# Earlier G projection, G copy and second xH copy within each group's step schedule, and a reordered start of the sync engine's loads

A Trainium2 kernel in raw Bass, reviewed for correctness before it was run.

## The reference

~~~python
import numpy as np
import jax
import jax.numpy as jnp
def _softmax(x, axis=-1):
    return jax.nn.softmax(x, axis=axis)
def _gelu(x):
    return jax.nn.gelu(x, approximate=True)
def _silu(x):
    return jax.nn.silu(x)
def _sigmoid(x):
    return jax.nn.sigmoid(x)
def _layernorm(x, axis=-1, eps=1e-05):
    m = jnp.mean(x, axis=axis, keepdims=True)
    v = jnp.var(x, axis=axis, keepdims=True)
    return (x - m) / jnp.sqrt(v + eps)
def _scatter_add(tgt, idx, src, axis=0):
    return tgt.at[idx].add(src)
def _segment_sum(src, seg, n):
    return jax.ops.segment_sum(src, seg, n)
kernel_name = 'mk_dlrm_tower_d1_rec_r8_0ed058'
def setup_inputs(seed: int=0):
    np.random.seed(seed)
    _w = jnp.asarray
    def _rec_inputs():
        import jax
        import jax.numpy as jnp
        _tk = jax.random.key(seed)
        dense_ctx = jax.random.normal(jax.random.fold_in(_tk, 190), (1024, 16), jnp.float32)
        ids = jnp.stack([jax.random.randint(jax.random.fold_in(_tk, 200 + f), (1024,), 0, v, jnp.int32) for f, v in enumerate([12500, 1000, 1250, 1000, 12500, 12500, 12500, 1000, 1000, 12500, 1250, 1250, 1000, 1000, 1000, 125000, 125000, 1000, 1250, 1000, 1000, 125000, 125000, 1250, 12500, 1000, 1000, 12500, 12500, 1250, 1250, 12500, 1250, 12500, 125000, 1250, 12500, 125000, 125000, 125000])], axis=1)
        tbl_0 = 0.05 * jax.random.normal(jax.random.fold_in(_tk, 500 + 0), (12500, 16), jnp.float32)
        tbl_1 = 0.05 * jax.random.normal(jax.random.fold_in(_tk, 500 + 1), (1000, 16), jnp.float32)
        tbl_2 = 0.05 * jax.random.normal(jax.random.fold_in(_tk, 500 + 2), (1250, 16), jnp.float32)
        tbl_3 = 0.05 * jax.random.normal(jax.random.fold_in(_tk, 500 + 3), (1000, 16), jnp.float32)
        tbl_4 = 0.05 * jax.random.normal(jax.random.fold_in(_tk, 500 + 4), (12500, 16), jnp.float32)
        tbl_5 = 0.05 * jax.random.normal(jax.random.fold_in(_tk, 500 + 5), (12500, 16), jnp.float32)
        tbl_6 = 0.05 * jax.random.normal(jax.random.fold_in(_tk, 500 + 6), (12500, 16), jnp.float32)
        tbl_7 = 0.05 * jax.random.normal(jax.random.fold_in(_tk, 500 + 7), (1000, 16), jnp.float32)
        tbl_8 = 0.05 * jax.random.normal(jax.random.fold_in(_tk, 500 + 8), (1000, 16), jnp.float32)
        tbl_9 = 0.05 * jax.random.normal(jax.random.fold_in(_tk, 500 + 9), (12500, 16), jnp.float32)
        tbl_10 = 0.05 * jax.random.normal(jax.random.fold_in(_tk, 500 + 10), (1250, 16), jnp.float32)
        tbl_11 = 0.05 * jax.random.normal(jax.random.fold_in(_tk, 500 + 11), (1250, 16), jnp.float32)
        tbl_12 = 0.05 * jax.random.normal(jax.random.fold_in(_tk, 500 + 12), (1000, 16), jnp.float32)
        tbl_13 = 0.05 * jax.random.normal(jax.random.fold_in(_tk, 500 + 13), (1000, 16), jnp.float32)
        tbl_14 = 0.05 * jax.random.normal(jax.random.fold_in(_tk, 500 + 14), (1000, 16), jnp.float32)
        tbl_15 = 0.05 * jax.random.normal(jax.random.fold_in(_tk, 500 + 15), (125000, 16), jnp.float32)
        tbl_16 = 0.05 * jax.random.normal(jax.random.fold_in(_tk, 500 + 16), (125000, 16), jnp.float32)
        tbl_17 = 0.05 * jax.random.normal(jax.random.fold_in(_tk, 500 + 17), (1000, 16), jnp.float32)
        tbl_18 = 0.05 * jax.random.normal(jax.random.fold_in(_tk, 500 + 18), (1250, 16), jnp.float32)
        tbl_19 = 0.05 * jax.random.normal(jax.random.fold_in(_tk, 500 + 19), (1000, 16), jnp.float32)
        tbl_20 = 0.05 * jax.random.normal(jax.random.fold_in(_tk, 500 + 20), (1000, 16), jnp.float32)
        tbl_21 = 0.05 * jax.random.normal(jax.random.fold_in(_tk, 500 + 21), (125000, 16), jnp.float32)
        tbl_22 = 0.05 * jax.random.normal(jax.random.fold_in(_tk, 500 + 22), (125000, 16), jnp.float32)
        tbl_23 = 0.05 * jax.random.normal(jax.random.fold_in(_tk, 500 + 23), (1250, 16), jnp.float32)
        tbl_24 = 0.05 * jax.random.normal(jax.random.fold_in(_tk, 500 + 24), (12500, 16), jnp.float32)
        tbl_25 = 0.05 * jax.random.normal(jax.random.fold_in(_tk, 500 + 25), (1000, 16), jnp.float32)
        tbl_26 = 0.05 * jax.random.normal(jax.random.fold_in(_tk, 500 + 26), (1000, 16), jnp.float32)
        tbl_27 = 0.05 * jax.random.normal(jax.random.fold_in(_tk, 500 + 27), (12500, 16), jnp.float32)
        tbl_28 = 0.05 * jax.random.normal(jax.random.fold_in(_tk, 500 + 28), (12500, 16), jnp.float32)
        tbl_29 = 0.05 * jax.random.normal(jax.random.fold_in(_tk, 500 + 29), (1250, 16), jnp.float32)
        tbl_30 = 0.05 * jax.random.normal(jax.random.fold_in(_tk, 500 + 30), (1250, 16), jnp.float32)
        tbl_31 = 0.05 * jax.random.normal(jax.random.fold_in(_tk, 500 + 31), (12500, 16), jnp.float32)
        tbl_32 = 0.05 * jax.random.normal(jax.random.fold_in(_tk, 500 + 32), (1250, 16), jnp.float32)
        tbl_33 = 0.05 * jax.random.normal(jax.random.fold_in(_tk, 500 + 33), (12500, 16), jnp.float32)
        tbl_34 = 0.05 * jax.random.normal(jax.random.fold_in(_tk, 500 + 34), (125000, 16), jnp.float32)
        tbl_35 = 0.05 * jax.random.normal(jax.random.fold_in(_tk, 500 + 35), (1250, 16), jnp.float32)
        tbl_36 = 0.05 * jax.random.normal(jax.random.fold_in(_tk, 500 + 36), (12500, 16), jnp.float32)
        tbl_37 = 0.05 * jax.random.normal(jax.random.fold_in(_tk, 500 + 37), (125000, 16), jnp.float32)
        tbl_38 = 0.05 * jax.random.normal(jax.random.fold_in(_tk, 500 + 38), (125000, 16), jnp.float32)
        tbl_39 = 0.05 * jax.random.normal(jax.random.fold_in(_tk, 500 + 39), (125000, 16), jnp.float32)
        _rk = jax.random.fold_in(_tk, 7)
        W_top1 = 0.05 * jax.random.normal(jax.random.fold_in(_tk, 801), (400, 512), jnp.float32)
        W_top2 = 0.0441942 * jax.random.normal(jax.random.fold_in(_tk, 802), (512, 256), jnp.float32)
        W_top3 = 0.0625 * jax.random.normal(jax.random.fold_in(_tk, 803), (256, 1), jnp.float32)
        b_top1 = jnp.zeros((512,), jnp.float32)
        b_top2 = jnp.zeros((256,), jnp.float32)
        return (dense_ctx, ids, tbl_0, tbl_1, tbl_2, tbl_3, tbl_4, tbl_5, tbl_6, tbl_7, tbl_8, tbl_9, tbl_10, tbl_11, tbl_12, tbl_13, tbl_14, tbl_15, tbl_16, tbl_17, tbl_18, tbl_19, tbl_20, tbl_21, tbl_22, tbl_23, tbl_24, tbl_25, tbl_26, tbl_27, tbl_28, tbl_29, tbl_30, tbl_31, tbl_32, tbl_33, tbl_34, tbl_35, tbl_36, tbl_37, tbl_38, tbl_39, W_top1, b_top1, W_top2, b_top2, W_top3)
    dense_ctx, ids, tbl_0, tbl_1, tbl_2, tbl_3, tbl_4, tbl_5, tbl_6, tbl_7, tbl_8, tbl_9, tbl_10, tbl_11, tbl_12, tbl_13, tbl_14, tbl_15, tbl_16, tbl_17, tbl_18, tbl_19, tbl_20, tbl_21, tbl_22, tbl_23, tbl_24, tbl_25, tbl_26, tbl_27, tbl_28, tbl_29, tbl_30, tbl_31, tbl_32, tbl_33, tbl_34, tbl_35, tbl_36, tbl_37, tbl_38, tbl_39, W_top1, b_top1, W_top2, b_top2, W_top3 = _rec_inputs()
    def _L0_rec_setup():
        import jax, jax.numpy as jnp
        import numpy as np
        B, M, D = (512, 40, 16)
        DIMS = [128, 128, 128]
        key = jax.random.key(seed)
        k_x, k0, k1, k2 = jax.random.split(key, 4)
        scale = lambda fan_in: (2.0 / fan_in) ** 0.5
        x0 = jax.random.normal(k_x, (B, M, D), dtype=jnp.float32)
        kern0 = jax.random.normal(k0, (DIMS[0], M, M), dtype=jnp.float32) * scale(M * M)
        kern1 = jax.random.normal(k1, (DIMS[1], DIMS[0], M), dtype=jnp.float32) * scale(DIMS[0] * M)
        kern2 = jax.random.normal(k2, (DIMS[2], DIMS[1], M), dtype=jnp.float32) * scale(DIMS[1] * M)
        return {'x0': x0, 'k0': kern0, 'k1': kern1, 'k2': kern2}
    _L0_rec_all = _L0_rec_setup()
    _L0_rec_in = {k: v for k, v in _L0_rec_all.items() if k in ('k0', 'k1', 'k2')}
    del _L0_rec_all
    return {'dense_ctx': dense_ctx, 'ids': ids, 'tbl_0': tbl_0, 'tbl_1': tbl_1, 'tbl_2': tbl_2, 'tbl_3': tbl_3, 'tbl_4': tbl_4, 'tbl_5': tbl_5, 'tbl_6': tbl_6, 'tbl_7': tbl_7, 'tbl_8': tbl_8, 'tbl_9': tbl_9, 'tbl_10': tbl_10, 'tbl_11': tbl_11, 'tbl_12': tbl_12, 'tbl_13': tbl_13, 'tbl_14': tbl_14, 'tbl_15': tbl_15, 'tbl_16': tbl_16, 'tbl_17': tbl_17, 'tbl_18': tbl_18, 'tbl_19': tbl_19, 'tbl_20': tbl_20, 'tbl_21': tbl_21, 'tbl_22': tbl_22, 'tbl_23': tbl_23, 'tbl_24': tbl_24, 'tbl_25': tbl_25, 'tbl_26': tbl_26, 'tbl_27': tbl_27, 'tbl_28': tbl_28, 'tbl_29': tbl_29, 'tbl_30': tbl_30, 'tbl_31': tbl_31, 'tbl_32': tbl_32, 'tbl_33': tbl_33, 'tbl_34': tbl_34, 'tbl_35': tbl_35, 'tbl_36': tbl_36, 'tbl_37': tbl_37, 'tbl_38': tbl_38, 'tbl_39': tbl_39, 'W_top1': W_top1, 'b_top1': b_top1, 'W_top2': W_top2, 'b_top2': b_top2, 'W_top3': W_top3, 'L0_rec_k0': _L0_rec_in['k0'], 'L0_rec_k1': _L0_rec_in['k1'], 'L0_rec_k2': _L0_rec_in['k2']}
def reference(dense_ctx, ids, tbl_0, tbl_1, tbl_2, tbl_3, tbl_4, tbl_5, tbl_6, tbl_7, tbl_8, tbl_9, tbl_10, tbl_11, tbl_12, tbl_13, tbl_14, tbl_15, tbl_16, tbl_17, tbl_18, tbl_19, tbl_20, tbl_21, tbl_22, tbl_23, tbl_24, tbl_25, tbl_26, tbl_27, tbl_28, tbl_29, tbl_30, tbl_31, tbl_32, tbl_33, tbl_34, tbl_35, tbl_36, tbl_37, tbl_38, tbl_39, W_top1, b_top1, W_top2, b_top2, W_top3, L0_rec_k0, L0_rec_k1, L0_rec_k2):
    import jax
    import jax.numpy as jnp
    def _L0_rec_ref(x0, k0, k1, k2):
        import jax, jax.numpy as jnp
        import numpy as np
        B, M, D = (512, 40, 16)
        DIMS = [128, 128, 128]
        x = x0
        outputs = []
        for k in (k0, k1, k2):
            x = jnp.einsum('bhd,bmd,ohm->bod', x, x0, k)
            outputs.append(jnp.sum(x, axis=-1))
        return jnp.concatenate(outputs, axis=1)
    e = jnp.stack([tbl_0[ids[:, 0]], tbl_1[ids[:, 1]], tbl_2[ids[:, 2]], tbl_3[ids[:, 3]], tbl_4[ids[:, 4]], tbl_5[ids[:, 5]], tbl_6[ids[:, 6]], tbl_7[ids[:, 7]], tbl_8[ids[:, 8]], tbl_9[ids[:, 9]], tbl_10[ids[:, 10]], tbl_11[ids[:, 11]], tbl_12[ids[:, 12]], tbl_13[ids[:, 13]], tbl_14[ids[:, 14]], tbl_15[ids[:, 15]], tbl_16[ids[:, 16]], tbl_17[ids[:, 17]], tbl_18[ids[:, 18]], tbl_19[ids[:, 19]], tbl_20[ids[:, 20]], tbl_21[ids[:, 21]], tbl_22[ids[:, 22]], tbl_23[ids[:, 23]], tbl_24[ids[:, 24]], tbl_25[ids[:, 25]], tbl_26[ids[:, 26]], tbl_27[ids[:, 27]], tbl_28[ids[:, 28]], tbl_29[ids[:, 29]], tbl_30[ids[:, 30]], tbl_31[ids[:, 31]], tbl_32[ids[:, 32]], tbl_33[ids[:, 33]], tbl_34[ids[:, 34]], tbl_35[ids[:, 35]], tbl_36[ids[:, 36]], tbl_37[ids[:, 37]], tbl_38[ids[:, 38]], tbl_39[ids[:, 39]]], axis=1)
    z = _L0_rec_ref(e, L0_rec_k0, L0_rec_k1, L0_rec_k2)
    z = z.reshape(z.shape[0], -1)
    h = jnp.concatenate([z, dense_ctx], axis=1)
    h = jnp.maximum(h @ W_top1 + b_top1, 0.0)
    h = jnp.maximum(h @ W_top2 + b_top2, 0.0)
    y = h @ W_top3
    return y
_drawn_inputs = setup_inputs
def setup_inputs(seed=0):
    import zlib
    import numpy as np
    out = dict(_drawn_inputs(seed))
    spreads = {'b_top1': (0.0, 0.477), 'b_top2': (0.0, 0.1)}
    factors = {'tbl_0': 7.401,
     'tbl_1': 6.876,
     'tbl_2': 6.725,
     'tbl_3': 6.996,
     'tbl_4': 7.091,
     'tbl_5': 7.02,
     'tbl_6': 6.775,
     'tbl_7': 7.19,
     'tbl_8': 6.546,
     'tbl_9': 7.028,
     'tbl_10': 6.78,
     'tbl_11': 6.674,
     'tbl_12': 6.609,
     'tbl_13': 6.889,
     'tbl_14': 6.731,
     'tbl_15': 6.642,
     'tbl_16': 7.074,
     'tbl_17': 6.113,
     'tbl_18': 7.138,
     'tbl_19': 6.417,
     'tbl_20': 7.133,
     'tbl_21': 7.536,
     'tbl_22': 6.821,
     'tbl_23': 6.374,
     'tbl_24': 7.202,
     'tbl_25': 6.592,
     'tbl_26': 6.708,
     'tbl_27': 6.666,
     'tbl_28': 6.458,
     'tbl_29': 7.025,
     'tbl_30': 6.984,
     'tbl_31': 7.003,
     'tbl_32': 6.871,
     'tbl_33': 6.056,
     'tbl_34': 6.781,
     'tbl_35': 6.09,
     'tbl_36': 6.464,
     'tbl_37': 6.421,
     'tbl_38': 7.087,
     'tbl_39': 6.064,
     'L0_rec_k1': 8.0,
     'L0_rec_k2': 8.0}
    for name, (base, spread) in spreads.items():
        noise = np.random.default_rng([zlib.crc32(name.encode()), seed]).standard_normal(out[name].shape)
        drawn = base * np.exp(spread * noise) if base else spread * noise
        out[name] = jnp.asarray(drawn.astype(out[name].dtype))
    for name, factor in factors.items():
        out[name] = (out[name] * factor).astype(out[name].dtype)
    return out
~~~

## The kernel before

This version passed the check below.

~~~python
from contextlib import ExitStack
import numpy as np
import concourse.bass as bass
from concourse import mybir
B, M, D, H = 1024, 40, 16, 128
TILE_B, GROUP_B, CHUNK_B = 128, 32, 8
TILES = B // TILE_B
GROUPS = TILE_B // GROUP_B
CHUNKS = GROUP_B // CHUNK_B
TILE_CHUNKS = GROUPS * CHUNKS
NG = GROUP_B * D
NC = CHUNK_B * D
BANK_M = 512 // H
STEPS = M // BANK_M
GSTEPS = STEPS * CHUNKS
DVE_STEPS = (0, 3, 5, 8)
ACT_STEPS = (1, 2, 4, 6, 7, 9)
NDVE, NACT = len(DVE_STEPS), len(ACT_STEPS)
SUMMED = NACT - 1
STTS = NDVE * BANK_M
ADDS = SUMMED - 1
RING = 5
REP = 3
PR = REP * M
BLOCKS = (M // 2 + 1) // REP
CHOSEN = 2
SLOTS = 4
GM = M + 1
TABLES = M
PARTIALS = BANK_M + 2 + BANK_M
PIECE = 256
PIECES = ((0, 256), (256, 512), (512, 768), (768, 896), (896, 1024))
OUTPUTS = 7
BESIDE = OUTPUTS * (len(PIECES) - 1)
CREDIT_STT = 2 * BANK_M
CREDIT_ACT = 2
CREDIT_ADD = 3
CREDIT_ONE = 1
def build(nc, ids, tables, ident_in, mask_in, select_in, k0a_in, k0b_in, k1_in, k2_in, w1_in, w1d_in,
          b1_in, w2_in, b2_in, w3_in, dense_in, out):
    f32, f32r, i32 = mybir.dt.float32, mybir.dt.float32r, mybir.dt.int32
    ALU, ACT, AX = mybir.AluOpType, mybir.ActivationFunctionType, mybir.AxisListType
    ctx = ExitStack()
    with ctx:
        def sb(name, shape, dt=f32):
            return ctx.enter_context(nc.sbuf_tensor(name, shape, dt))
        def sem(name):
            return ctx.enter_context(nc.semaphore(name))
        idx = sb("idx", [TILE_B, M], i32)
        rows = sb("rows", [TILE_B, M, D])
        ident = sb("ident", [128, 128])
        mask = sb("mask", [128, CHUNK_B])
        w0H = sb("w0H", [PR, BLOCKS, H], f32r)
        w0L = sb("w0L", [PR, BLOCKS, H], f32r)
        k1H = sb("k1H", [H, M * H], f32r)
        k1L = sb("k1L", [H, M * H], f32r)
        k2 = sb("k2", [H, M, H])
        b1 = sb("b1", [128, 4])
        b2 = sb("b2", [128, 2])
        w1 = sb("w1", [128, 3, 512])
        w1d = sb("w1d", [128, 512])[96:96 + D, :]
        w2 = sb("w2", [128, 4, 256])
        w3 = sb("w3", [128, 2])
        packed = sb("packed", [128, TILE_B * D])
        e = packed[0:M, :].rearrange("m (b d) -> m b d", d=D)
        dense = packed[96:96 + D, 0:B]
        y = packed[96:97, B:2 * B]
        eT = sb("eT", [128, TILE_CHUNKS, M])
        eTg = sb("eTg", [128, 2, CHUNKS, M])
        eRep = sb("eRep", [PR, NG])
        prod = sb("prod", [PR, SLOTS, NG])
        prodH = sb("prodH", [PR, 2, NG], f32r)
        prodL = sb("prodL", [PR, 2, NG], f32r)
        xH = sb("xH", [H, NG], f32r)
        xL = sb("xL", [H, NG], f32r)
        scaled = sb("scaled", [128, 4, BANK_M * H])
        part = sb("part", [128, 2, PARTIALS, H])
        x2 = sb("x2", [128, 2, H])
        eBlk = sb("eBlk", [128, 2, CHUNKS, CHUNK_B, GM])
        G = sb("G", [H, 2, GM, TILE_B])
        z1 = sb("z1", [H, B])
        z2 = sb("z2", [H, B])
        z3 = sb("z3", [H, B])
        h1 = sb("h1", [128, 4, PIECE])
        h2 = sb("h2", [128, 2, PIECE])
        Gflat = G[:, :, :, :].rearrange("p a m b -> p (a m b)")
        k1raw = Gflat[:, 0:M * H]
        w0a = Gflat[0:PR, M * H:M * H + BLOCKS * H]
        after = M * H + 2 * BLOCKS * H
        select = Gflat[0:M, after:after + (1 + CHOSEN) * PR]
        w0b = Gflat[0:PR, M * H + BLOCKS * H:M * H + 2 * BLOCKS * H]
        def bank(name):
            return ctx.enter_context(nc.psum_tensor(name, [128, 512], f32))
        Y = [bank(f"Y{i}") for i in range(RING)]
        pP = bank("pP")
        pX1, pG = bank("pX1"), bank("pG")
        FIRST_PREP = (Y[0], Y[1], Y[2], Y[3], Y[4], pP)
        FIRST_SEL = (Y[0], Y[1], Y[2])
        e2 = nc.dram_tensor("e2", (2 * M, B * D), f32, kind="Internal").ap()
        idx_in, consts_in, w0_in, k1_loaded, tail_in = map(
            sem, ("idx_in", "consts_in", "w0_in", "k1_loaded", "tail_in"))
        gathered = sem("gathered")
        gathered_most = sem("gathered_most")
        w0_sum = sem("w0_sum")
        w0_high = sem("w0_high")
        k_ready = sem("k_ready")
        prep_ps = sem("prep_ps")
        e_copied = sem("e_copied")
        e_stored = sem("e_stored")
        eT_ready = sem("eT_ready")
        sel_ps = sem("sel_ps")
        rep_copied = sem("rep_copied")
        rep_in = sem("rep_in")
        shift_in = [sem("shift_in01"), sem("shift_in23")]
        prod_ready = sem("prod_ready")
        prodH_ready = sem("prodH_ready")
        prodL_ready = sem("prodL_ready")
        prod_used = sem("prod_used")
        xH_ready = sem("xH_ready")
        xL_ready = sem("xL_ready")
        y_dve = sem("y_dve")
        y_act = sem("y_act")
        stt_done = sem("stt_done")
        act_done = sem("act_done")
        add_done = sem("add_done")
        x2_ready = sem("x2_ready")
        eTg_in = [sem("eTg_in0"), sem("eTg_in1")]
        eBlk_in = [sem("eBlk_in0"), sem("eBlk_in1")]
        g_ps = sem("g_ps")
        g_copied = sem("g_copied")
        z3_ps = sem("z3_ps")
        z3_ready = sem("z3_ready")
        z2_ready = sem("z2_ready")
        blk_clear = sem("blk_clear")
        mlp_ps = sem("mlp_ps")
        mlp_act = sem("mlp_act")
        stored = sem("stored")
        block = ctx.enter_context(nc.Block())
        PRODUCT_AT = [4 + 7 * j // 2 for j in range(BLOCKS)]
        HIGH, LOW, ADD = 2, 4, 9
        PREP_AT = (5, 10, 15, 20, 26, 32)
        Z3_FROM, Z3_TO, Z3_COPY = 22, 43, 45
        SUM_X2 = 6
        MAKE_G, COPY_G = 3, 4
        DENSE_FIRST = 4
        DENSE_AT = [5 * n for n in range(DENSE_FIRST)] + [48 + 11 * n // 2 for n in range(20)] + [160] * 4
        def dense_bank(n):
            return pP if n < BESIDE else Y[n % RING]
        MOST = TABLES - 5
        def wait_bank_free(pe, S, s):
            c, i = divmod(s - RING, STEPS)
            C = S * CHUNKS + c
            if i in DVE_STEPS:
                pe.wait_ge(stt_done, BANK_M * (NDVE * C + DVE_STEPS.index(i) + 1) + CREDIT_STT)
            else:
                pe.wait_ge(act_done, NACT * C + ACT_STEPS.index(i) + 1 + CREDIT_ACT)
        def group_count(T, g):
            return T * (GROUPS // 2) + g // 2 + 1
        def in_steps(bank_work, others):
            for s in range(GSTEPS):
                for at, what in others:
                    if at == s:
                        what()
                bank_work(s)
            for at, what in others:
                if at >= GSTEPS:
                    what()
        def all_tiles(eng, tile):
            tile(0, True, False)
            with eng.Fori(1, TILES - 1) as t:
                tile(t, False, False)
            tile(TILES - 1, False, True)
        @block.sync
        def _(sp):
            sp.dma_start(idx[:, :], ids[0:TILE_B, :]).then_inc(idx_in, 16)
            sp.dma_start(ident[:, :], ident_in).then_inc(consts_in, 16)
            sp.dma_start(select, select_in).then_inc(consts_in, 16)
            sp.dma_start(mask[:, :], mask_in).then_inc(consts_in, 16)
            sp.dma_start(w0a, k0a_in).then_inc(w0_in, 16)
            sp.dma_start(w0b, k0b_in).then_inc(w0_in, 16)
            sp.dma_start(k1raw, k1_in).then_inc(k1_loaded, 16)
            sp.dma_start(k2[:, :, :], k2_in).then_inc(tail_in, 16)
            sp.dma_start(b1[:, :], b1_in).then_inc(tail_in, 16)
            sp.dma_start(b2[:, :], b2_in).then_inc(tail_in, 16)
            sp.dma_start(w3[:, :], w3_in).then_inc(tail_in, 16)
            def store_e(T):
                sp.wait_ge(e_copied, 4 * (T + 1))
                dst = e2[:, bass.ds(T * TILE_B * D, TILE_B * D)]
                sp.dma_start(dst.rearrange("(two m) n -> m two n", two=2),
                             packed[0:M, None, :].to_broadcast([M, 2, TILE_B * D])
                             ).then_inc(e_stored, 16)
            def repeated(S, row, between):
                base = e2[row:row + 1, bass.ds(S * NG, NG)]
                return bass.AP(base.tensor, base.offset,
                               [(between * B * D, REP), (B * D, M), (1, NG)])
            def shifted(S, j0, n):
                for j in range(j0, j0 + n):
                    sp.dma_start(prod[:, j % SLOTS, :], repeated(S, REP * j, 1)
                                 ).then_inc(shift_in[j0 % SLOTS // 2], 16)
            def first_blocks(S):
                sp.wait_ge(prod_ready, BLOCKS * S)
                sp.dma_start(eRep[:, :], repeated(S, 0, 0)).then_inc(rep_in, 16)
                sp.wait_ge(prodL_ready, BLOCKS * S - 1)
                shifted(S, 0, 2)
                sp.wait_ge(prodL_ready, BLOCKS * S)
                shifted(S, 2, 2)
            def last_blocks(S):
                sp.wait_ge(prodL_ready, BLOCKS * S + 2)
                shifted(S, 4, 2)
                sp.wait_ge(prodL_ready, BLOCKS * S + 3)
                shifted(S, 6, 1)
            def next_indices(T):
                sp.wait_ge(prep_ps, 6 * (T - 1) + 4)
                sp.dma_start(idx[:, :], ids[bass.ds(T * TILE_B, TILE_B), :]).then_inc(idx_in, 16)
            def scalars_of(T, g):
                S = T * GROUPS + g
                if g == 0:
                    sp.wait_ge(eT_ready, 2 * (T + 1))
                if not (isinstance(T, int) and S < 2):
                    sp.wait_ge(stt_done, STTS * CHUNKS * (S - 1) + CREDIT_STT)
                    sp.wait_ge(act_done, NACT * CHUNKS * (S - 1) + CREDIT_ACT)
                    sp.wait_ge(g_ps, CHUNKS * (S - 1) + CREDIT_ONE)
                src = eT[:, g * CHUNKS:(g + 1) * CHUNKS, :]
                sp.dma_start(eTg[:, g % 2, :, :], src).then_inc(eTg_in[g % 2], 16)
                for b in range(CHUNK_B):
                    n = slice(b * D, (b + 1) * D)
                    sp.dma_start(eBlk[n, g % 2, :, b, 0:M],
                                 eT[n, g * CHUNKS:(g + 1) * CHUNKS, :]).then_inc(eBlk_in[g % 2], 16)
            def group(T, g, nxt, after, store, indices):
                S = T * GROUPS + g
                if nxt:
                    last_blocks(S + 1)
                    scalars_of(T + (g + 1) // GROUPS, (g + 1) % GROUPS)
                if store:
                    store_e(T + 1)
                    sp.wait_ge(e_stored, 16 * (T + 2))
                if indices:
                    next_indices(T + 2)
                if after:
                    first_blocks(S + 2)
            def tile(T, prepare, indices, last):
                for g in range(GROUPS):
                    group(T, g, not (last and g == GROUPS - 1), not (last and g >= GROUPS - 2),
                          g == 2 and prepare, g == 2 and indices)
            next_indices(1)
            store_e(0)
            sp.wait_ge(e_stored, 16)
            shifted(0, CHOSEN, SLOTS - CHOSEN)
            last_blocks(0)
            sp.wait_ge(blk_clear, 3)
            scalars_of(0, 0)
            sp.dma_start(w1[:, :, :], w1_in).then_inc(tail_in, 16)
            sp.dma_start(w1d, w1d_in).then_inc(tail_in, 16)
            sp.dma_start(w2[:, :, :], w2_in).then_inc(tail_in, 16)
            sp.dma_start(dense, dense_in).then_inc(tail_in, 16)
            first_blocks(1)
            tile(0, True, True, False)
            with sp.Fori(1, TILES - 2) as T:
                tile(T, True, True, False)
            tile(TILES - 2, True, False, False)
            tile(TILES - 1, False, False, True)
            sp.wait_ge(tail_in, 128)
            sp.wait_ge(mlp_act, OUTPUTS * len(PIECES))
            sp.dma_start(out.rearrange("b one -> one b"), y[:, :]).then_inc(stored, 16)
            sp.wait_ge(stored, 16)
        @block.gpsimd
        def _(pool):
            pool.sem_inc(add_done, CREDIT_ADD)
            def gather(f, done=gathered):
                pool.indirect_dma_start(rows[:, f, :], None, tables[f],
                                        bass.IndirectOffsetOnAxis(idx[:, f:f + 1], 0)
                                        ).then_inc(done, 16)
            pool.wait_ge(idx_in, 16)
            for f in range(TABLES):
                gather(f, gathered_most if f < MOST else gathered)
            pool.memset(eBlk[:, :, :, :, :], 0.0).then_inc(blk_clear, 1)
            pool.wait_ge(blk_clear, 1)
            pool.wait_ge(consts_in, 48)
            for slot in range(2):
                pool.tensor_copy(eBlk[:, slot, :, :, M],
                                 mask[:, None, :].to_broadcast([128, CHUNKS, CHUNK_B])
                                 ).then_inc(blk_clear, 1)
            early, late = 11, 8
            ahead = [3, 3, 3, 4, 4]
            behind = [3] * 7 + [2]
            assert sum(ahead) + sum(behind) == TABLES
            fields = {}
            f = 0
            for ch, n in [*zip(range(early, TILE_CHUNKS), ahead), *zip(range(late), behind)]:
                fields[ch] = list(range(f, f + n))
                f += n
            def tile(T, gather_next, gather_after):
                for ch in range(TILE_CHUNKS):
                    C = T * TILE_CHUNKS + ch
                    acc = part[:, ch % 2, 0:BANK_M, :].rearrange("p a h -> p (a h)")
                    due = list(fields.get(ch, ())) if (gather_after if ch >= early
                                                       else gather_next) else []
                    if ch == early and due:
                        pool.wait_ge(idx_in, 16 * (T + 3))
                    for i in range(1, SUMMED):
                        k = ch * SUMMED + i
                        pool.wait_ge(act_done, NACT * C + i + 1 + CREDIT_ACT)
                        if i == 1:
                            pool.wait_ge(x2_ready, C)
                            a, b_ = scaled[:, (k - 1) % 4, :], scaled[:, k % 4, :]
                        else:
                            pool.wait_ge(add_done, ADDS * C + (i - 1) + CREDIT_ADD)
                            a, b_ = acc, scaled[:, k % 4, :]
                        pool.tensor_tensor(acc, a, b_, ALU.add).then_inc(add_done, 1)
                        if due:
                            gather(due.pop(0))
            pool.wait_ge(idx_in, 32)
            for ch in range(early, TILE_CHUNKS):
                for f in fields[ch]:
                    gather(f)
            tile(0, True, True)
            with pool.Fori(1, TILES - 2) as T:
                tile(T, True, True)
            tile(TILES - 2, True, False)
            tile(TILES - 1, False, False)
        @block.vector
        def _(dve):
            dve.sem_inc(stt_done, CREDIT_STT)
            dve.sem_inc(x2_ready, CREDIT_ONE)
            dve.wait_ge(w0_in, 32)
            dve.tensor_tensor(w0a, w0a, w0b, ALU.add).then_inc(w0_sum, 1)
            dve.wait_ge(w0_high, 1)
            dve.tensor_tensor(w0L[:, :, :].rearrange("p j h -> p (j h)"), w0a,
                              w0H[:, :, :].rearrange("p j h -> p (j h)").bitcast(f32),
                              ALU.subtract).then_inc(k_ready, 1)
            dve.wait_ge(w0_high, 2)
            dve.tensor_tensor(k1L[:, :], k1raw, k1H[:, :].bitcast(f32),
                              ALU.subtract).then_inc(k_ready, 1)
            def product(S, j):
                if j == 0:
                    dve.wait_ge(rep_in, 16 * S)
                if j % 2 == 0:
                    per_group = 64 if j % SLOTS == 0 else 48
                    before = 16 * CHOSEN if j % SLOTS == 0 else 0
                    dve.wait_ge(shift_in[j % SLOTS // 2],
                                per_group * S + (32 if j < SLOTS else per_group) - before)
                p = prod[:, j % SLOTS, :]
                dve.tensor_tensor(p, p, eRep[:, :], ALU.mult).then_inc(prod_ready, 1)
            def first_product(j):
                if j == 0:
                    dve.wait_ge(rep_copied, 1)
                dve.wait_ge(sel_ps, j + 2)
                dve.tensor_tensor(prod[:, j % SLOTS, :], FIRST_SEL[1 + j][0:PR, :], eRep[:, :],
                                  ALU.mult).then_inc(prod_ready, 1)
            def product_l(S, j):
                dve.wait_ge(prodH_ready, BLOCKS * S + j + 1)
                dve.wait_ge(prod_used, BLOCKS * S + max(j - 1, 0))
                dve.tensor_tensor(prodL[:, j % 2, :], prod[:, j % SLOTS, :],
                                  prodH[:, j % 2, :].bitcast(f32),
                                  ALU.subtract).then_inc(prodL_ready, 1)
            def x_low(S, part_):
                lo, hi = ((0, 3 * NC), (3 * NC, NG))[part_]
                dve.wait_ge(xH_ready, 2 * S + part_ + 1)
                if part_:
                    dve.tensor_reduce(z1[:, bass.ds(S * GROUP_B, GROUP_B)],
                                      pX1[:, :].rearrange("h (b d) -> h b d", d=D),
                                      AX.X, ALU.add)
                dve.tensor_tensor(xL[:, lo:hi], pX1[:, lo:hi], xH[:, lo:hi].bitcast(f32),
                                  ALU.subtract).then_inc(xL_ready, 1)
            def sum_x2(C, slot):
                dve.wait_ge(add_done, ADDS * (C + 1) + CREDIT_ADD)
                dve.wait_ge(stt_done, STTS * (C + 1) + CREDIT_STT)
                dve.wait_ge(act_done, NACT * (C + 1) + CREDIT_ACT)
                dve.wait_ge(g_ps, C)
                dve.tensor_reduce(x2[:, slot, :], part[:, slot, :, :].rearrange("p a h -> p h a"),
                                  AX.X, ALU.add).then_inc(x2_ready, 1)
            def group(T, g, nxt, prep, first, zero):
                S = T * GROUPS + g
                def bank_work(s):
                    c, i = divmod(s, STEPS)
                    if i not in DVE_STEPS:
                        return
                    C = S * CHUNKS + c
                    k = DVE_STEPS.index(i)
                    if s == 0:
                        dve.wait_ge(eTg_in[g % 2], 16 * group_count(T, g))
                    if k == 0:
                        dve.wait_ge(x2_ready, C)
                    dve.wait_ge(y_dve, NDVE * C + k + 1)
                    for q in range(BANK_M):
                        u = k * BANK_M + q
                        scalar = eTg[:, g % 2, c, i * BANK_M + q:i * BANK_M + q + 1]
                        y_q = Y[s % RING][:, q * H:(q + 1) * H]
                        acc = part[:, c % 2, BANK_M + u % 2, :]
                        if u < 2:
                            dve.tensor_scalar(acc, y_q, scalar, None,
                                              ALU.mult).then_inc(stt_done, 1)
                        else:
                            dve.wait_ge(stt_done, STTS * C + u - 1 + CREDIT_STT)
                            dve.scalar_tensor_tensor(acc, y_q, scalar, acc, ALU.mult,
                                                     ALU.add).then_inc(stt_done, 1)
                others = [(3, lambda: x_low(S, 1))]
                if nxt:
                    for j, at in enumerate(PRODUCT_AT):
                        others.append((at, lambda j=j: product(S + 1, j)))
                        others.append((at + LOW, lambda j=j: product_l(S + 1, j)))
                    others.append((35, lambda: x_low(S + 1, 0)))
                for c in range(CHUNKS):
                    if not (first and c == 0):
                        others.append((c * STEPS + SUM_X2, lambda c=c: sum_x2(
                            S * CHUNKS + c - 1, (c + 1) % 2)))
                in_steps(bank_work, others)
            def tile(T, first, last):
                for g in range(GROUPS):
                    end = g == GROUPS - 1
                    group(T, g, not (last and end), g == 2 and not last, first and g == 0, first)
            for j in range(CHOSEN):
                first_product(j)
            for j in range(CHOSEN):
                product_l(0, j)
            for j in range(CHOSEN, BLOCKS + 1):
                if j < BLOCKS:
                    product(0, j)
                if j > CHOSEN:
                    product_l(0, j - 1)
            x_low(0, 0)
            all_tiles(dve, tile)
            sum_x2(TILES * TILE_CHUNKS - 1, 1)
        @block.scalar
        def _(act):
            act.sem_inc(act_done, CREDIT_ACT)
            act.preload_act_table(ACT.Relu)
            act.wait_ge(w0_sum, 1)
            act.activation(w0H[:, :, :].rearrange("p j h -> p (j h)"), w0a,
                           ACT.Copy).then_inc(w0_high, 1)
            act.wait_ge(k1_loaded, 16)
            act.activation(k1H[:, :], k1raw, ACT.Copy).then_inc(w0_high, 1)
            def prep_e(T, r, bank=pP):
                act.wait_ge(prep_ps, 6 * T + r + 1)
                if r == 0 and not (isinstance(T, int) and T == 0):
                    act.wait_ge(e_stored, 16 * T)
                src = bank[0:M, :].rearrange("m (d b) -> m b d", d=4)
                act.activation(e[:, :, 4 * r:4 * r + 4], src, ACT.Copy).then_inc(e_copied, 1)
            def prep_eT(T, r, bank=pP):
                act.wait_ge(prep_ps, 6 * T + 4 + r + 1)
                if r == 0 and not (isinstance(T, int) and T == 0):
                    act.wait_ge(eTg_in[1], 16 * (GROUPS // 2) * T)
                    act.wait_ge(eBlk_in[0], 16 * CHUNK_B * (GROUPS // 2) * T)
                    act.wait_ge(eBlk_in[1], 16 * CHUNK_B * (GROUPS // 2) * T)
                half = TILE_CHUNKS // 2
                act.activation(eT[:, r * half:(r + 1) * half, :].rearrange("n c m -> n (c m)"),
                               bank[:, 0:half * M], ACT.Copy).then_inc(eT_ready, 1)
            def product_h(S, j):
                act.wait_ge(prod_ready, BLOCKS * S + j + 1)
                act.wait_ge(prod_used, BLOCKS * S + max(j - 1, 0))
                act.activation(prodH[:, j % 2, :], prod[:, j % SLOTS, :],
                               ACT.Copy).then_inc(prodH_ready, 1)
            def x_high(S, part_):
                lo, hi = ((0, 3 * NC), (3 * NC, NG))[part_]
                act.wait_ge(prod_used, BLOCKS * (S + 1))
                act.activation(xH[:, lo:hi], pX1[:, lo:hi], ACT.Copy).then_inc(xH_ready, 1)
            def copy_G(C, T, ch):
                act.wait_ge(g_ps, C + 1 + CREDIT_ONE)
                dst = G[:, bass.ds(T % 2, 1), :, ch * CHUNK_B:(ch + 1) * CHUNK_B]
                act.activation(dst.rearrange("h one m b -> h (one b) m"),
                               pG[:, 0:CHUNK_B * GM].rearrange("h (b m) -> h b m", m=GM),
                               ACT.Copy).then_inc(g_copied, 1)
            def copy_z2(T):
                act.wait_ge(g_copied, TILE_CHUNKS * (T + 1))
                act.activation(z2[:, bass.ds(T * TILE_B, TILE_B)],
                               G[:, bass.ds(T % 2, 1), M, :].rearrange("h one b -> h (one b)"),
                               ACT.Copy).then_inc(z2_ready, 1)
            def activate(n):
                piece, k = divmod(n, OUTPUTS)
                lo, hi = PIECES[piece]
                w = hi - lo
                ps = dense_bank(n)[:, 0:w]
                if n == 0:
                    act.wait_ge(tail_in, 128)
                act.wait_ge(mlp_ps, n + 1)
                if k < 4:
                    a = act.activation(h1[:, k, 0:w], ps, ACT.Relu, bias=b1[:, k:k + 1])
                elif k < 6:
                    a = act.activation(h2[:, k - 4, 0:w], ps, ACT.Relu, bias=b2[:, k - 4:k - 3])
                else:
                    a = act.activation(y[:, lo:hi], ps[0:1, :], ACT.Copy)
                a.then_inc(mlp_act, 1)
            def copy_z3(T, bank):
                act.wait_ge(z3_ps, T + 1)
                act.activation(z3[:, bass.ds(T * TILE_B, TILE_B)], bank[:, 0:TILE_B],
                               ACT.Copy).then_inc(z3_ready, 1)
            def group(T, g, nxt, prep, first, zero, last):
                S = T * GROUPS + g
                def bank_work(s):
                    c, i = divmod(s, STEPS)
                    if i not in ACT_STEPS:
                        return
                    C = S * CHUNKS + c
                    k = ACT_STEPS.index(i)
                    if s == ACT_STEPS[0]:
                        act.wait_ge(eTg_in[g % 2], 16 * group_count(T, g))
                    if k < SUMMED:
                        act.wait_ge(add_done, ADDS * C + k)
                        dst = scaled[:, (c * SUMMED + k) % 4, :]
                    else:
                        act.wait_ge(x2_ready, C)
                        dst = part[:, c % 2, BANK_M + 2:PARTIALS, :].rearrange("n a h -> n (a h)")
                    act.wait_ge(y_act, NACT * C + k + 1)
                    for q in range(BANK_M):
                        a = act.activation(dst[:, q * H:(q + 1) * H],
                                           Y[s % RING][:, q * H:(q + 1) * H], ACT.Copy,
                                           scale=eTg[:, g % 2, c, i * BANK_M + q:i * BANK_M + q + 1])
                    a.then_inc(act_done, 1)
                others = [(2, lambda: x_high(S, 1))]
                for c in range(CHUNKS):
                    ch = g * CHUNKS + c - 2
                    if not (first and c < 2):
                        others.append((c * STEPS + COPY_G, lambda c=c, ch=ch: copy_G(
                            S * CHUNKS + c - 2, T if ch >= 0 else T - 1, ch % TILE_CHUNKS)))
                if g == 0 and not zero:
                    others.append((STEPS + COPY_G + 1, lambda: copy_z2(T - 1)))
                if g == Z3_COPY // GSTEPS and not zero:
                    others.append((Z3_COPY % GSTEPS, lambda: copy_z3(T - 1, pP)))
                if prep:
                    for r in range(4):
                        others.append((PREP_AT[r] + 1, lambda r=r: prep_e(T + 1, r)))
                    for r in range(2):
                        others.append((PREP_AT[4 + r] + 1, lambda r=r: prep_eT(T + 1, r)))
                if last:
                    for n, at in enumerate(DENSE_AT):
                        if min(at // GSTEPS, GROUPS - 1) == g:
                            others.append((at - g * GSTEPS + 2, lambda n=n: activate(n)))
                if nxt:
                    for j, at in enumerate(PRODUCT_AT):
                        others.append((at + HIGH, lambda j=j: product_h(S + 1, j)))
                    others.append((34, lambda: x_high(S + 1, 0)))
                in_steps(bank_work, others)
            def tile(T, first, last):
                for g in range(GROUPS):
                    end = g == GROUPS - 1
                    group(T, g, not (last and end), g == 2 and not last, first and g == 0, first,
                          last)
            for r in range(4):
                prep_e(0, r, FIRST_PREP[r])
            act.wait_ge(sel_ps, 1)
            act.activation(eRep[:, :], FIRST_SEL[0][0:PR, :], ACT.Copy).then_inc(rep_copied, 1)
            for j in range(CHOSEN):
                product_h(0, j)
            for r in range(2):
                prep_eT(0, r, FIRST_PREP[4 + r])
            for j in range(CHOSEN, BLOCKS):
                product_h(0, j)
            x_high(0, 0)
            all_tiles(act, tile)
            for ch in range(TILE_CHUNKS - 2, TILE_CHUNKS):
                copy_G((TILES - 1) * TILE_CHUNKS + ch, TILES - 1, ch)
            copy_z2(TILES - 1)
            copy_z3(TILES - 1, pG)
            for n in range(BESIDE, OUTPUTS * len(PIECES)):
                activate(n)
        @block.tensor
        def _(pe):
            pe.sem_inc(g_ps, CREDIT_ONE)
            def prep(T, r, bank=pP):
                pe.wait_ge(consts_in, 48)
                if r == 0:
                    pe.wait_ge(gathered, 16 * (TABLES * (T + 1) - MOST))
                if bank is pP and not (isinstance(T, int) and T == 0):
                    if r == 0:
                        pe.wait_ge(eT_ready, 2 * T)
                        if not (isinstance(T, int) and T == 1):
                            pe.wait_ge(z3_ready, T - 1)
                    elif r < 4:
                        pe.wait_ge(e_copied, 4 * T + r)
                    elif r == 5:
                        pe.wait_ge(eT_ready, 2 * T + 1)
                if r == 4:
                    pe.wait_ge(e_copied, 4 * T + 4)
                if r < 4:
                    for q in range(4):
                        ps, x = bank[0:M, q * TILE_B:(q + 1) * TILE_B], rows[:, :, 4 * r + q]
                        if q == 0:
                            pe.matmul(ps, x, ident[:, :], start=True, stop=True)
                        else:
                            a = pe.transpose(ps, x, ident[:, :])
                else:
                    half = TILE_CHUNKS // 2
                    for q in range(half):
                        c = (r - 4) * half + q
                        ps = bank[:, q * M:(q + 1) * M]
                        x = e[:, c * CHUNK_B:(c + 1) * CHUNK_B, :].rearrange("m b d -> m (b d)")
                        if q == 0:
                            pe.matmul(ps, x, ident[0:M, 0:M], start=True, stop=True)
                        else:
                            a = pe.transpose(ps, x, ident[0:M, 0:M])
                a.then_inc(prep_ps, 1)
            def choose(i):
                pe.matmul(FIRST_SEL[i][0:PR, :], select[:, i * PR:(i + 1) * PR], packed[0:M, 0:NG],
                          start=True, stop=True).then_inc(sel_ps, 1)
            def add_block(S, j):
                pe.wait_ge(prodL_ready, BLOCKS * S + j + 1)
                if j == 0:
                    pe.wait_ge(xL_ready, 2 * S)
                pe.matmul(pX1[:, :], w0H[:, j, :], prodH[:, j % 2, :], start=j == 0, stop=False)
                pe.matmul(pX1[:, :], w0L[:, j, :], prodH[:, j % 2, :], start=False, stop=False)
                pe.matmul(pX1[:, :], w0H[:, j, :], prodL[:, j % 2, :], start=False,
                          stop=j == BLOCKS - 1).then_inc(prod_used, 1)
            def make_G(C, T, ch):
                g, c = divmod(ch, CHUNKS)
                slot = ch % 2
                pe.wait_ge(x2_ready, C + 1 + CREDIT_ONE)
                if c == 0:
                    pe.wait_ge(eBlk_in[g % 2], 16 * CHUNK_B * group_count(T, g))
                pe.wait_ge(g_copied, C)
                pe.matmul(pG[:, 0:CHUNK_B * GM], x2[:, slot, :],
                          eBlk[:, g % 2, c, :, :].rearrange("n b m -> n (b m)"), start=True,
                          stop=True).then_inc(g_ps, 1)
            def z3_part(T, m0, m1, bank):
                if m0 == 0:
                    pe.wait_ge(g_copied, TILE_CHUNKS * (T + 1))
                    if bank is pP:
                        pe.wait_ge(eT_ready, 2 * (T + 2))
                        if isinstance(T, int) and T == TILES - 2:
                            pe.wait_ge(mlp_act, DENSE_FIRST)
                for m in range(m0, m1):
                    a = pe.matmul(bank[:, 0:TILE_B], k2[:, m, :],
                                  G[:, bass.ds(T % 2, 1), m, :].rearrange("h one b -> h (one b)"),
                                  start=m == 0, stop=m == M - 1)
                if m1 == M:
                    a.then_inc(z3_ps, 1)
            def dense_output(n):
                piece, k = divmod(n, OUTPUTS)
                lo, hi = PIECES[piece]
                b, w = slice(lo, hi), hi - lo
                ps = dense_bank(n)[:, 0:w]
                if n == 0:
                    pe.wait_ge(tail_in, 128)
                    pe.wait_ge(eT_ready, 2 * TILES)
                if n == DENSE_FIRST:
                    pe.wait_ge(z3_ready, TILES - 1)
                if 0 < n < BESIDE:
                    pe.wait_ge(mlp_act, n)
                if n == BESIDE:
                    pe.wait_ge(stt_done, STTS * TILES * TILE_CHUNKS + CREDIT_STT)
                    pe.wait_ge(act_done, NACT * TILES * TILE_CHUNKS + CREDIT_ACT)
                if n >= BESIDE + RING:
                    pe.wait_ge(mlp_act, n - RING + 1)
                if k == 0:
                    tiles = -(-hi // TILE_B)
                    pe.wait_ge(z2_ready, tiles)
                    pe.wait_ge(z3_ready, tiles)
                if k < 4:
                    o = slice(k * 128, (k + 1) * 128)
                    pe.matmul(ps, w1[:, 0, o], z1[:, b], start=True, stop=False)
                    pe.matmul(ps, w1[:, 1, o], z2[:, b], start=False, stop=False)
                    pe.matmul(ps, w1[:, 2, o], z3[:, b], start=False, stop=False)
                    a = pe.matmul(ps, w1d[:, o], dense[:, b], start=False, stop=True)
                elif k < 6:
                    pe.wait_ge(mlp_act, OUTPUTS * piece + 4)
                    for i in range(4):
                        a = pe.matmul(ps, w2[:, i, (k - 4) * 128:(k - 3) * 128], h1[:, i, 0:w],
                                      start=i == 0, stop=i == 3)
                else:
                    pe.wait_ge(mlp_act, OUTPUTS * piece + 6)
                    for i in range(2):
                        a = pe.matmul(ps[0:1, :], w3[:, i:i + 1], h2[:, i, 0:w],
                                      start=i == 0, stop=i == 1)
                a.then_inc(mlp_ps, 1)
            def group(T, g, nxt, prep_next, first, zero, last):
                S = T * GROUPS + g
                def bank_work(s):
                    c, i = divmod(s, STEPS)
                    if s == 0:
                        pe.wait_ge(xL_ready, 2 * S + 1)
                    if s == 3 * STEPS:
                        pe.wait_ge(xL_ready, 2 * S + 2)
                    if not (first and s < RING):
                        wait_bank_free(pe, S, s)
                    x, w = slice(c * NC, (c + 1) * NC), slice(i * 512, (i + 1) * 512)
                    pe.matmul(Y[s % RING][:, :], xH[:, x], k1H[:, w], start=True, stop=False)
                    pe.matmul(Y[s % RING][:, :], xH[:, x], k1L[:, w], start=False, stop=False)
                    pe.matmul(Y[s % RING][:, :], xL[:, x], k1H[:, w], start=False,
                              stop=True).then_inc(y_dve if i in DVE_STEPS else y_act, 1)
                others = []
                for c in range(CHUNKS):
                    ch = g * CHUNKS + c - 2
                    if not (first and c < 2):
                        others.append((c * STEPS + MAKE_G, lambda c=c, ch=ch: make_G(
                            S * CHUNKS + c - 2, T if ch >= 0 else T - 1, ch % TILE_CHUNKS)))
                if not zero:
                    ms = np.linspace(0, M, Z3_TO - Z3_FROM + 1).astype(int).tolist()
                    for at, m0, m1 in zip(range(Z3_FROM, Z3_TO), ms, ms[1:]):
                        if at // GSTEPS == g:
                            others.append((at % GSTEPS, lambda m0=m0, m1=m1: z3_part(
                                T - 1, m0, m1, pP)))
                if prep_next:
                    for r, at in enumerate(PREP_AT):
                        others.append((at, lambda r=r: prep(T + 1, r)))
                if last:
                    for n, at in enumerate(DENSE_AT):
                        if min(at // GSTEPS, GROUPS - 1) == g:
                            others.append((at - g * GSTEPS, lambda n=n: dense_output(n)))
                if nxt:
                    for j, at in enumerate(PRODUCT_AT):
                        others.append((at + ADD, lambda j=j: add_block(S + 1, j)))
                in_steps(bank_work, others)
            def tile(T, first, last):
                for g in range(GROUPS):
                    end = g == GROUPS - 1
                    group(T, g, not (last and end), g == 2 and not last, first and g == 0, first,
                          last)
            pe.wait_ge(consts_in, 48)
            pe.wait_ge(gathered_most, 16 * MOST)
            for i in range(16):
                pe.matmul(pG[:, 0:128], ident[:, :], ident[:, :], start=True, stop=True)
            for r in range(4):
                prep(0, r, FIRST_PREP[r])
            pe.wait_ge(e_copied, 4)
            for i in range(1 + CHOSEN):
                choose(i)
            prep(0, 4, FIRST_PREP[4])
            prep(0, 5, FIRST_PREP[5])
            pe.wait_ge(k_ready, 1)
            for j in range(BLOCKS):
                add_block(0, j)
            pe.wait_ge(k_ready, 2)
            all_tiles(pe, tile)
            for ch in range(TILE_CHUNKS - 2, TILE_CHUNKS):
                make_G((TILES - 1) * TILE_CHUNKS + ch, TILES - 1, ch)
            z3_part(TILES - 1, 0, M, pG)
            for n in range(BESIDE, OUTPUTS * len(PIECES)):
                dense_output(n)
def _constants():
    mask = (np.arange(128)[:, None] // D == np.arange(CHUNK_B)[None, :]).astype(np.float32)
    a, rep, j = np.arange(M), np.arange(REP), np.arange(CHOSEN)
    row = (a + rep[:, None] + REP * j[:, None, None]) % M
    row = np.concatenate([np.tile(a, REP), row.reshape(-1)])
    select = (np.arange(M)[:, None] == row).astype(np.float32)
    return np.eye(128, dtype=np.float32), mask, select
def kernel(**inputs):
    import concourse.bacc as bacc
    from concourse.bass_utils import run_bass_kernel_spmd
    x = {k: np.asarray(v) for k, v in inputs.items()}
    ident, mask, select = _constants()
    k0 = x["L0_rec_k0"]
    a = np.arange(M)
    k0a = np.zeros((BLOCKS, REP, M, H), np.float32)
    k0b = np.zeros((BLOCKS, REP, M, H), np.float32)
    for s in range(BLOCKS * REP):
        k0a[s // REP, s % REP] = k0[:, a, (a + s) % M].T
        if 0 < s < M // 2:
            k0b[s // REP, s % REP] = k0[:, (a + s) % M, a].T
    def by_row(k):
        return np.ascontiguousarray(k.transpose(1, 2, 0, 3).reshape(PR, BLOCKS * H))
    arrays = {
        "ids": x["ids"],
        **{f"tbl_{f}": x[f"tbl_{f}"] for f in range(TABLES)},
        "ident": ident, "mask": mask, "select": select,
        "k0a": by_row(k0a), "k0b": by_row(k0b),
        "k1": x["L0_rec_k1"].transpose(1, 2, 0).reshape(H, M * H),
        "k2": x["L0_rec_k2"].transpose(1, 2, 0),
        "w1": x["W_top1"][0:3 * H].reshape(3, H, 512).transpose(1, 0, 2),
        "w1d": x["W_top1"][3 * H:],
        "b1": x["b_top1"].reshape(4, 128).T,
        "w2": x["W_top2"].reshape(4, 128, 256).transpose(1, 0, 2),
        "b2": x["b_top2"].reshape(2, 128).T,
        "w3": x["W_top3"].reshape(2, 128).T,
        "dense": x["dense_ctx"].T,
    }
    arrays = {f"in_{k}": np.ascontiguousarray(v) for k, v in arrays.items()}
    nc = bacc.Bacc("TRN2", target_bir_lowering=False, num_devices=1)
    aps = {k: nc.dram_tensor(k, v.shape, mybir.dt.from_np(v.dtype), kind="ExternalInput").ap()
           for k, v in arrays.items()}
    out = nc.dram_tensor("out", (B, 1), mybir.dt.float32, kind="ExternalOutput").ap()
    names = ("ident", "mask", "select", "k0a", "k0b", "k1", "k2", "w1", "w1d", "b1", "w2", "b2",
             "w3", "dense")
    build(nc, aps["in_ids"], [aps[f"in_tbl_{f}"] for f in range(TABLES)],
          *[aps[f"in_{k}"] for k in names], out)
    r = run_bass_kernel_spmd(nc, [arrays], core_ids=[0])
    return r.results[0]["out"]
~~~

## The change

The change tightens the software pipeline. The G matmul and its evacuation move one step earlier in each chunk, and the copy of the last quarter of `pX1` into `xH` moves one step earlier in each group. At start-up the sync engine fetches the shifted embedding rows for group 1 before the dense-layer weights, which nothing needs until the last tile. The arithmetic and the semaphore totals are meant to stay as they were.

~~~diff
--- before.py
+++ after.py
@@ -140,9 +140,9 @@
         HIGH, LOW, ADD = 2, 4, 9
         PREP_AT = (5, 10, 15, 20, 26, 32)
         Z3_FROM, Z3_TO, Z3_COPY = 22, 43, 45
         SUM_X2 = 6
-        MAKE_G, COPY_G = 3, 4
+        MAKE_G, COPY_G = 2, 3
         DENSE_FIRST = 4
         DENSE_AT = [5 * n for n in range(DENSE_FIRST)] + [48 + 11 * n // 2 for n in range(20)] + [160] * 4
         def dense_bank(n):
             return pP if n < BESIDE else Y[n % RING]
@@ -248,13 +248,13 @@
             shifted(0, CHOSEN, SLOTS - CHOSEN)
             last_blocks(0)
             sp.wait_ge(blk_clear, 3)
             scalars_of(0, 0)
+            first_blocks(1)
             sp.dma_start(w1[:, :, :], w1_in).then_inc(tail_in, 16)
             sp.dma_start(w1d, w1d_in).then_inc(tail_in, 16)
             sp.dma_start(w2[:, :, :], w2_in).then_inc(tail_in, 16)
             sp.dma_start(dense, dense_in).then_inc(tail_in, 16)
-            first_blocks(1)
             tile(0, True, True, False)
             with sp.Fori(1, TILES - 2) as T:
                 tile(T, True, True, False)
             tile(TILES - 2, True, False, False)
@@ -505,9 +505,9 @@
                         a = act.activation(dst[:, q * H:(q + 1) * H],
                                            Y[s % RING][:, q * H:(q + 1) * H], ACT.Copy,
                                            scale=eTg[:, g % 2, c, i * BANK_M + q:i * BANK_M + q + 1])
                     a.then_inc(act_done, 1)
-                others = [(2, lambda: x_high(S, 1))]
+                others = [(1, lambda: x_high(S, 1))]
                 for c in range(CHUNKS):
                     ch = g * CHUNKS + c - 2
                     if not (first and c < 2):
                         others.append((c * STEPS + COPY_G, lambda c=c, ch=ch: copy_G(
~~~

## The check

The check is the build for the chip, then a run in the instruction-level simulator with its race detector on. The run must end, and the outputs must be finite and agree with the reference within bounds. The ways it can end:

A. it passes
B. a data race: two accesses to the same memory (SBUF, PSUM or DRAM) that nothing orders, a PSUM bank conflict among them
C. a semaphore race: a wait that different increments can meet, or an increment or clear that is not ordered with a wait and can change what the wait sees
D. deadlock or hang: instructions wait on each other for ever, whether the build finds the cycle, the simulator stops, or the run times out
E. NaN or inf turns up in an output or on the way
F. wrong values: finite, but they differ from the reference by more than the check allows
G. a read of memory that was never written or still holds another tile's data, or an access out of bounds
H. the build refuses the kernel: no space, an operand or instruction that the hardware rules do not allow, or a check of the builder such as low-precision accumulation
I. the chip stops the program with an error

## The review, before the run

**Sync queue.** `first_blocks(1)` now precedes the loads of `w1`, `w1d`, `w2` and `dense`.
- Its waits are `prod_ready` 7 and `prodL_ready` 6 and 7. The prologue products of group 0 meet them, and these do not depend on the moved loads.
- `tail_in` still totals 8 × 16 = 128, and its waits ask only for 128.
- `dense` lands in partitions 96..111 of `packed`, away from `e` in 0..39. Safe.

**MAKE_G, COPY_G.** PE runs `make_G` at steps 2, 12, 22 and 32, and ACT runs `copy_G` at 3, 13, 23 and 33.
- `make_G` for chunk c-2 needs `sum_x2`, which sits at step 6 of chunk c-1 in the DVE stream. That is still earlier, so there is no cycle.
- `pe.wait_ge(g_copied, C)` protects `pG`. `dve.wait_ge(g_ps, C)` protects the `x2` slot.
- At step 32 PE does `make_G` and then `prep(5)`. At 33 ACT does `copy_G` and then `prep_eT(1)`. The order is the same on both engines.
- `copy_z2` moves to 14, behind the copy at 13. `z3_part` at 22 still follows the copy it waits for.
- The first `copy_G` overwrites the `k1raw` alias only after `x2_ready`, which follows DVE's `k1L` subtraction. Safe.
- Dense steps on PE wait for ACT work at least three steps back. No deadlock found.

**x_high(S, 1) at step 1, SBUF side.** It overwrites `xH[:, 3*NC:NG]`, last read by PE at steps 30..39 of the previous group. ACT has already waited on `y_act` for step 39, so this is safe. `x_low(S, 1)` still waits for `xH_ready` 2S+2.

**x_high(S, 1) at step 1, PSUM side.** This place deserves the least trust. `pX1` is one bank read by both ACT and DVE. `x_low(S, 0)` on DVE reads columns 0..383 and `x_high(S, 1)` on ACT reads columns 384..511, over the same 128 partitions.

The old order came through PE:
- `x_low(S, 0)` increments `xL_ready`.
- PE waits for it at `if s == 0: pe.wait_ge(xL_ready, 2 * S + 1)`.
- PE's step 1 increments `y_act`, ACT's `bank_work(1)` waits for that, and `x_high` followed at step 2.

`in_steps` runs the extra work before `bank_work(s)`, so at step 1 `x_high` now comes before that `y_act` wait. Its only wait is `prod_used >= BLOCKS * (S + 1)`, already met for `x_high(S, 0)`.

Other paths do not replace the lost one. In the steady state `x_low(S, 0)` is at DVE step 35 of the previous group.
- ACT's last wait before the new position is `y_act` for step 39.
- PE's step 39 waits for ACT's step 34, and its step 38 for DVE's step 33.
- `x2_ready` and `add_done` reach back only to `sum_x2` at step 26.

None of these covers DVE step 35.

Group 0 makes the overlap concrete. ACT finishes `x_high(0, 0)`, has no work at step 0, and goes straight to `x_high(0, 1)` with `prod_used` already 7. The increment that ends `x_high(0, 0)` also releases `x_low(0, 0)` on DVE. Both engines then read `pX1` together.

The Trainium skill's PSUM page counts two engines in one bank and quadrant as a collision even for two reads of disjoint columns. Every other bank that both engines read (`Y[0]` to `Y[3]`) has a PE write, with waits on both sides, between one engine's read and the other's.

**Numerics and shapes.** The instructions and operands are unchanged. If the simulator tolerates two readers of one bank, the values come out right, and that is the main route to a pass.

Chances: A 24%, B 69%, C 2%, D 2%, E 0.5%, F 1%, G 0.5%, H 0.5%, I 0.5%.

Forecast: B.

## The result

The version failed with a data race.

~~~text
PsumBankConflict: PSUM bank conflict (core 0): DVE READ(pX1) and the earlier Activation READ(pX1) both use PSUM bank 6, partitions 0-31, and nothing orders them: the earlier instruction is Activation instruction #18 and engine DVE is only synchronized with Activation instructions through #17. Two engines may not access one 2048-byte PSUM bank within the same 32-partition quadrant at the same time, reads included and whether or not their bytes overlap (here partitions 0-127 on Activation and 0-127 on DVE): the bank is one single-ported RAM per partition and the hardware does not arbitrate. On trn2 the NEFF runs to completion and NRT reports TRAINIUM_NC_ERROR_TYPE_PSUM_COLLISION (NRT_EXEC_COMPLETED_WITH_ERR, code 1004), a colliding read can return corrupted data and a colliding Activation or DVE write is mostly dropped; measured for every pairing of a PE write, an Activation read or write and a DVE read or write in one block, clean across quadrants and across banks. Order the two with a semaphore wait, or put them on different banks. (neuron-cc's scheduler fences such pairs, in a pass concourse does not run; Tile serializes the accesses to each PSUM bank.)
Prior Instruction I-5728 : ACT Activation wait:S[prod_used]>=7 out=[dt.float32r@xH_set+384:[[512, 128], [1, 128]]] in=[dt.float32@pX1_set+384:[[512, 128], [1, 128]], 0, 1, 0] func=ActivationFunctionType.Copy  update:S[xH_ready]++1
Current Instruction I-2363 : DVE TensorTensor wait:S[xH_ready]>=1 out=[dt.float32r@xL_set:[[512, 128], [1, 384]]] in=[dt.float32@pX1_set:[[512, 128], [1, 384]], dt.float32@xH_set:[[512, 128], [1, 384]]] op=AluOpType.subtract  update:S[xL_ready]++1
~~~

## The repair

A later version passed the same check. Against the failing version:

~~~diff
--- before.py
+++ after.py
@@ -452,7 +452,10 @@
                                ACT.Copy).then_inc(prodH_ready, 1)
             def x_high(S, part_):
                 lo, hi = ((0, 3 * NC), (3 * NC, NG))[part_]
-                act.wait_ge(prod_used, BLOCKS * (S + 1))
+                if part_ == 0:
+                    act.wait_ge(prod_used, BLOCKS * (S + 1))
+                else:
+                    act.wait_ge(xL_ready, 2 * S + 1)
                 act.activation(xH[:, lo:hi], pX1[:, lo:hi], ACT.Copy).then_inc(xH_ready, 1)
             def copy_G(C, T, ch):
                 act.wait_ge(g_ps, C + 1 + CREDIT_ONE)
~~~

## Why

The fault is the move of `x_high(S, 1)` in ACT's step list, from `others = [(2, lambda: x_high(S, 1))]` to `others = [(1, lambda: x_high(S, 1))]`. The call kept its old wait, and that wait never ordered it against `x_low(S, 0)` on DVE.

The two instructions in the message can be identified from their waits and columns.
- `BLOCKS` is (40 // 2 + 1) // 3 = 7, so `prod_used` >= 7 is `BLOCKS * (S + 1)` with S = 0. Reading `pX1` from column 384 makes the ACT instruction `x_high(0, 1)`.
- The DVE subtraction waits for `xH_ready` >= 1 and reads columns 0 to 383, so it is `x_low(0, 0)`.

The tool's numbers agree. ACT's prologue holds 2 + 4 + 1 + 2 + 2 + 5 + 1 = 17 `activation` calls, and the seventeenth is `x_high(0, 0)`. DVE's wait for `xH_ready` >= 1 is met by that one, hence "through #17". The eighteenth is `x_high(0, 1)`, and DVE has by then waited for nothing later than #17.

The events run as follows. `x_high(0, 0)` ends and increments `xH_ready`, which releases `x_low(0, 0)` on DVE. ACT enters group 0, finds nothing at step 0, and reaches step 1. `in_steps` runs the `others` of a step before `bank_work(s)`, so `x_high(0, 1)` comes ahead of the step's `y_act` wait. Its own wait on `prod_used` was already met by `x_high(0, 0)`. Both engines may now read bank 6 on all 128 partitions at once. The columns differ, but the rule concerns the bank and the quadrant.

At step 2 the order came indirectly. PE waits for `xL_ready` at `2 * S + 1` before its step 0. Its step 1 then increments `y_act`, and ACT's `bank_work(1)` waits for that. `x_high(S, 1)` came after that wait.

The repair states the missing edge. For part 1, `act.wait_ge(xL_ready, 2 * S + 1)` holds ACT until `x_low(S, 0)` has finished. `x_low` increments `xL_ready` twice per group, part 0 first, so 2S + 1 is exactly that instruction.

Dropping the `prod_used` wait for part 1 loses nothing, because `x_high(S, 0)` is earlier in ACT's stream and makes the same wait. The other neighbours were already ordered:
- `x_low(S, 1)`, including its `tensor_reduce`, waits for `xH_ready` 2S + 2.
- `add_block(S + 1, 0)`, the next PE write to `pX1`, waits for `xL_ready` 2(S + 1).

No cycle appears. In code order `x_high(S, 0)` comes first on ACT, `x_low(S, 0)` on DVE waits for it, and `x_high(S, 1)` then waits for `x_low(S, 0)`.

This cures the fault and does not merely silence the checker: the reads are serialised by a semaphore attached to the first reader. The copy stays at step 1. The new `MAKE_G, COPY_G` values and the moved `first_blocks(1)` are untouched by the repair, and the repaired version passes. They had no part in the failure.

The report covers group 0 only. By the code, later groups lack the edge too: `x_low(S + 1, 0)` sits at DVE step 35, and no wait by ACT before its new position reaches that far. No run shows that case. Moving the call back to step 2 should also work (not run by itself).

## On a chip

Yes, where the two reads overlap in time, which they can do in group 0: `x_high(0, 1)` follows `x_high(0, 0)` directly on ACT, and the end of `x_high(0, 0)` releases `x_low(0, 0)` on DVE. The Trainium skill's PSUM page reports that an ACT read and a DVE read of one bank and quadrant, disjoint columns included, raised the collision error (status 1004) in every measured execute of a test made to overlap the two engines' accesses, and that colliding reads mostly returned wrong data. This kernel itself was not run on a chip.

## The review in hindsight

The review named the fault, the pair of instructions and the letter. The deciding step was to ask what had ordered the two reads of `pX1` before the change, and to find that the order came through PE: `xL_ready`, then PE's step 1, then `y_act`. It then read `in_steps` closely enough to see that it "runs the extra work before `bank_work(s)`", so that a shift of one step crossed the `y_act` wait.

It also made the case concrete with group 0, where "ACT finishes `x_high(0, 0)`, has no work at step 0, and goes straight to `x_high(0, 1)`". The tool reported `x_high(0, 1)` against `x_low(0, 0)`, the two reads that the review put together.

Its clearance of the G moves and of the sync reorder held as well, since the repaired version keeps both and passes. The steady-state argument is consistent with the code, but the report does not reach that far. One sentence was too wide: "Dense steps on PE wait for ACT work at least three steps back" does not hold for the last three entries of `DENSE_AT`, all 160. Those run in order after the step loop on both engines, so the conclusion stands.

## What to carry to other kernels

When an instruction moves in a hand-scheduled stream, list every wait it used to follow and now precedes, including waits made by neighbouring work for other purposes; any of them may have been its only ordering with another engine. For PSUM, check pairs of readers too: two engines reading disjoint columns of one bank and quadrant need an order. If that order hangs on a position in the schedule, add a direct wait on the other reader's own increment before moving the code.
